# Fewer row tiles transposed on TensorE at the start, with a fully re-drawn issue order for the manual schedule

A Trainium2 kernel in Tile, reviewed for correctness before it was run.

## The reference

~~~python
import numpy as np
import jax
import jax.numpy as jnp
def _softmax(x, axis=-1):
    return jax.nn.softmax(x, axis=axis)
def _gelu(x):
    return jax.nn.gelu(x, approximate=True)
def _silu(x):
    return jax.nn.silu(x)
def _sigmoid(x):
    return jax.nn.sigmoid(x)
def _layernorm(x, axis=-1, eps=1e-05):
    m = jnp.mean(x, axis=axis, keepdims=True)
    v = jnp.var(x, axis=axis, keepdims=True)
    return (x - m) / jnp.sqrt(v + eps)
def _scatter_add(tgt, idx, src, axis=0):
    return tgt.at[idx].add(src)
def _segment_sum(src, seg, n):
    return jax.ops.segment_sum(src, seg, n)
kernel_name = 'mk_cond_resid_d1_seqx_r2_4806c4'
def setup_inputs(seed: int=0):
    np.random.seed(seed)
    _w = jnp.asarray
    def _rec_inputs():
        import jax
        import jax.numpy as jnp
        _rk = jax.random.key(seed)
        x = 0.000341 + 1 * jax.random.normal(jax.random.fold_in(_rk, 1), (4, 1024, 512), jnp.float32)
        _lenS = 1024 - jax.random.randint(jax.random.fold_in(_rk, 7), (4,), 0, max(1, 1024 // 4) + 1, jnp.int32)
        _lenS2 = 1024 - jax.random.randint(jax.random.fold_in(_rk, 8), (4,), 0, max(1, 1024 // 4) + 1, jnp.int32)
        cond_512 = -0.003599 + 1.01223 * jax.random.normal(jax.random.fold_in(_rk, 11), (4, 256), jnp.float32)
        return (x, cond_512)
    x, cond_512 = _rec_inputs()
    def _L0_cond_setup():
        import jax, jax.numpy as jnp
        import numpy as np
        B, L, D = (8, 1024, 512)
        key = jax.random.key(seed)
        k0, k1, k2, k3 = jax.random.split(key, 4)
        hidden0 = jax.random.normal(k0, (B, D // 2), dtype=jnp.float32)
        hidden1 = jax.random.normal(k1, (B, D // 2), dtype=jnp.float32)
        x = jax.random.normal(k2, (B, L, D), dtype=jnp.float32)
        W = jax.random.normal(k3, (3 * D, D), dtype=jnp.float32) * (1.0 / np.sqrt(3 * D))
        b = jnp.zeros((D,), dtype=jnp.float32)
        return {'hidden0': hidden0, 'hidden1': hidden1, 'x': x, 'W': W, 'b': b}
    _L0_cond_all = _L0_cond_setup()
    _L0_cond_in = {k: v for k, v in _L0_cond_all.items() if k in ('W', 'b')}
    del _L0_cond_all
    return {'x': x, 'cond_512': cond_512, 'L0_cond_W': _L0_cond_in['W'], 'L0_cond_b': _L0_cond_in['b']}
def reference(x, cond_512, L0_cond_W, L0_cond_b):
    import jax
    import jax.numpy as jnp
    def _L0_cond_ref(hidden0, hidden1, x, W, b):
        import jax, jax.numpy as jnp
        import numpy as np
        B, L, D = (8, 1024, 512)
        hidden = jnp.concatenate([hidden0, hidden1], axis=-1)
        x_mean = jnp.mean(x, axis=1, keepdims=True)
        ones_L = jnp.ones((1, L, 1), dtype=x.dtype)
        fused = jnp.concatenate([x, x_mean * ones_L, hidden[:, None, :] * ones_L], axis=-1)
        relation = jax.nn.relu(jnp.einsum('bld,do->blo', fused, W) + b)
        return relation
    x = x + _L0_cond_ref(cond_512, cond_512, x, L0_cond_W, L0_cond_b)
    return x
_drawn_inputs = setup_inputs
def setup_inputs(seed=0):
    import zlib
    import numpy as np
    out = dict(_drawn_inputs(seed))
    spreads = {'L0_cond_b': (0.0, 0.1)}
    factors = {}
    for name, (base, spread) in spreads.items():
        noise = np.random.default_rng([zlib.crc32(name.encode()), seed]).standard_normal(out[name].shape)
        drawn = base * np.exp(spread * noise) if base else spread * noise
        out[name] = jnp.asarray(drawn.astype(out[name].dtype))
    for name, factor in factors.items():
        out[name] = (out[name] * factor).astype(out[name].dtype)
    return out
~~~

## The kernel before

This version passed the check below.

~~~python
from contextlib import ExitStack
import concourse.bass as bass
import concourse.tile as tile
from concourse import mybir
from concourse._compat import with_exitstack
from concourse.masks import make_identity
F32 = mybir.dt.float32
F32R = mybir.dt.float32r
BF16 = mybir.dt.bfloat16
AF = mybir.ActivationFunctionType
ALU = mybir.AluOpType
AX = mybir.AxisListType
PSUM = bass.MemoryType.PSUM
WAYS = "KKKKKKKKKKKKBBBBBBBBBBBBBBBBIIII"
ORDER = """
W0@a fill X0.0 X0.1 W1 fill relu fill W2 fill X0.2 fill W3 B fill X0.3 Z4.0 y0.0@d y0.1@a y0.2@p fill T0.0 T0.1 h0.0
T0.2 T0.3 fill wh0r@d h0.1 wh0l@d p0.0.0 wl0r@p l0.0@d h0.2 wl0l@p y1.0@d y1.1@a p0.0.1 h0.3 l0.1@d T1.0 T1.1 T1.2
T1.3 wh1@d h1.0 p0.0.2 l1.0@d h1.1 p0.1.0 p1.0.0 Z4.2 h1.2 p0.1.1 l0.2@d l0.3@d wl1@p p1.0.2 l1.1@d h1.3 p1.0.1 Z4.1
p1.1.0 wh2@a l1.2@d p1.1.1 y2.0@d p0.2.0 wl2@p l1.3@d T2.0 T2.1 T2.2 T2.3 p1.2.0 Z4.3 Z5.0 Z5.2 Z5.1 Z5.3 p0.2.1 h2.0
p2.0.0 p1.2.2 h2.1 h2.2 h2.3 l2.0@d p2.0.1 l2.1@d p2.1 wh3@a p1.3.1 C p1.2.1 V p0.1.2 p1.1.2 l2.2@d wl3@d p1.3.2
y3.0@p T3.1 T3.2 h3.2 l2.3@d h3.1 T4.3 h4.3 p0.2.2 p2.2 T4.1 l3.2@d T4.0 l4.3@p l3.1@d h4.1 p2.3 Z6.3 h4.0 l4.0@d
p0.3.2 Z6.0 ac1@p Z6.2 T3.3 h3.3 Z6.1 p0.3.1 T3.0 h3.0 M0 l3.3@d T4.2 h4.2 l4.2@d p3.1 M1 p4.0 M2 p0.3.0 p4.3 p3.3
T5.3 h5.3 l4.1@d K0@a l3.0@d p3.0 M3 ac0@p t1 Z7.1 T5.2 h5.2 T5.1 t3 T5.0 h5.0 p4.1 p1.3.0 p2.0.2 K2@d l5.0@d Z7.2
K1@a t0 t2 h5.1 g0.0 to0@d l5.1@d p4.2 g0.1 p3.2 d0.0 K3@a p6.0 K4@a Z7.0 p5.0 p6.1 d0.1 l5.2@d Z7.3 g1.0 p7.1 l5.3@d
p6.3 T6.3 h6.3 T6.0 h6.0 p7.2 p6.2 T6.2 h6.2 as0 Z8.3 T6.1 Z9.2 h6.1 l6.3@p p5.3 l6.2@d p5.1 d1.0 p9.3 g2.0 m0.0 m0.1
m0.2 m0.3 p7.0 g1.1 K6@a p8.3 Z8.1 p7.3 K7@a p5.2 K5@d f0 fa0 l6.1@p d1.1 p11.3 d2.0 p8.1 vh0 p10.3 g2.1 p10.1 p11.2
vl0 pb0 bc0@a as1 p8.2 l6.0@d p8.0 d2.1 p9.1 p9.0 p10.2 p9.2 T7.2 h7.2 T7.3 T7.0 Z8.2 l7.2@d p10.0 T7.1 h7.0 p12.2
p11.0 l7.0@d h7.3 l7.3@d p12.3 h7.1 p11.1 K8@a Z8.0 b2@p to1@d m1.0 K10@a m1.1 K9@a b0@p b6@p r6@a g3.0 r2@a b1@p
p13.0 l7.1@p m1.2 b3@p Z9.0 p15.3 p13.1 p14.3 p15.1 r1@a Z10.2 m1.3 p13.2 f1 T8.0 p12.1 r0@a Z9.3 X2.0 T8.1 r3@a p14.1
fa1 Z9.1 vh1 p15.2 T8.3 h8.3 vl1 F1@p Z10.0 F0@d T8.2 h8.0 l8.0@d F2@p d3.0 pb1 h8.1 T9.0 h8.2 X1.1 S0 p12.0 g3.1
p14.0 l8.3@p T9.3 l8.2@d T9.2 X5.0 K11@a l8.1@p bc1@a p13.3 p14.2 F3@p p16.1 h9.3 T9.1 p16.0 p16.3 h9.0 K14 b9@p K13
p18.0 Z11.0 K12 S1 Z10.1 Z10.3 b5@d b4@p h9.1 h9.2 to2@p p18.3 p17.0 as2 m2.0 m2.1 X1.0 m2.2 p19.3 Z11.1 p15.0 F6@p
l9.0@d m2.3 l9.1@d p18.2 d3.1 p19.0 r14@a K15 p19.1 f2 fa2 r13@a l9.3@p l9.2@d Z11.3 p18.1 vh2 vl2 X4.0 p17.2 b10@p
p16.2 p20.3 r5@a p17.3 T10.2 b7@p pb2 r7@a F7@d r10@a T10.1 r4@a Z11.2 b11@p F4@p T10.0 p20.1 F5@p p20.2 S3 S6 h10.2
bc2@a K16 T10.3 K18 h10.0 h10.1 as3 l10.1@p b8@p l10.2@d X3.0 r9@a F9@p p17.1 K17 S5 l10.0@d p19.2 K19 X2.1 X3.1 p20.0
T11.2 r17@a X6.0 h10.3 l10.3@d p21.0 T11.3 p21.2 r11@a r8@a F8@p p21.1 X5.1 h11.3 p22.2 p21.3 S2 h11.2 F11@p F17@p S7
T11.1 r15@a F15@p p24.2 p22.0 K21 r21@a p23.1 X4.1 p22.3 p23.2 S17 p23.0 K20 p25.1 F21@p p25.0 p25.2 F10@d r19@a h11.1
X6.1 T11.0 h11.0 S4 to3@d S8 m3.0 p24.1 S11 X7.1 p23.3 r16@a F16@p m3.1 m3.2 m3.3 l11.3@p p26.2 p24.0 K23 p26.1 S16 f3
fa3 vh3 r23@a p26.0 l11.0@d p24.3 vl3 p22.1 r12@a X7.0 K22 p25.3 r18@d F19@p S19 F13@p S13 pb3 p26.3 p27.3 bc3@a F12@p
r22@a S12 P28 p27.1 K25 p27.2 l11.2@d P30 S9 F18@p p28.2 F14@d S14 S18 S10 r25@a p30.2 l11.1@p K26 p28.0 F25@d S25
P31l p27.0 F23@p S23 r26@a p30.0 K24 r20@d p31.2l F26@p K27 p31.0l r24@a p31.1l P29 p31.3l S15 F20@p p30.3 P31r F31l
S31l S26 F22@d S22 S20 p29.1 p28.1 r27@d p29.0 F24@d S24 F27@p p28.3 p29.3 F28 S21 S28 S27 p30.1 p29.2 F30 S30 p31.1r
F29 S29 p31.0r p31.3r p31.2r F31r S31r
""".split()
@with_exitstack
def kernel_body(
    ctx: ExitStack,
    tc: tile.TileContext,
    x: bass.AP,
    cond: bass.AP,
    W: bass.AP,
    b: bass.AP,
    out: bass.AP,
):
    nc = tc.nc
    B, L, D = x.shape
    H = cond.shape[1]
    P, Q, NQ = 128, 32, 4
    J = D // P
    KH = H // P
    NK = L // P
    NT = B * NK
    LAST = NT - 1
    HALF = D // 2
    S_BUFS, O_BANKS, Z_BUFS, X_SLOTS, PARKS = 14, 5, 3, 6, 12
    E = 4
    UNITS = [(0, 1), (1, 1), (2, 1), (3, 1), (4, 2), (6, 2)] + [(t, 4) for t in range(8, NT, 4)]
    BY_PE = (0, 1, 2, 3)
    Y_PARTS = {0: [(0, 1), (1, 1), (2, 2)], 1: [(0, 2), (2, 2)]}
    X_SLOT = [2, 3, 4, 5, 0, 1, 2, 3]
    X_PARTS = {0: [(0, 1), (1, 1), (2, 1), (3, 1)]}
    W_SLOT, COND_SLOT = 0, 1
    big = ctx.enter_context(tc.tile_pool(name="big", bufs=1))
    banks = ctx.enter_context(tc.tile_pool(name="banks", bufs=1, space=PSUM))
    ctx.enter_context(tc.manual_schedule())
    def sb(name, shape, dtype=F32):
        return big.tile(shape, dtype, name=name)
    xs = [sb(f"x{i}", [P, 4, D]) for i in range(X_SLOTS)]
    zs = [sb(f"z{i}", [P, 4 * NQ, P]) for i in range(Z_BUFS)]
    w_hi = sb("w_hi", [P, J, D], F32R)
    w_lo = sb("w_lo", [P, J, D], F32R)
    w_mean = sb("w_mean", [P, J, D])
    his = [sb(f"hi{i}", [P, D], F32R) for i in range(S_BUFS)]
    los = [sb(f"lo{i}", [P, D], F32R) for i in range(S_BUFS)]
    parks = [sb(f"o{i}", [P, D]) for i in range(PARKS)]
    biases = [sb(f"bias{r}", [P, D]) for r in range(B)]
    wc = sb("wc", [P, KH, D])
    turned = [sb(f"xT{i}", [P, D]) for i in range(2)]
    terms = [sb(f"term{i}", [P, D]) for i in range(2)]
    conds = [sb(f"cond{i}", [P, D]) for i in range(2)]
    fold = sb("fold", [P // 2, D])
    v_acc = sb("v_acc", [P, D], F32R)
    b_sb = sb("b_sb", [P, D])
    c_sb = biases[B - 1][:Q, :H]
    ones = sb("ones", [P, P], F32R)
    warm = sb("warm", [P, P], BF16)
    cT = sb("cT", [P, KH, Q])
    sums = sb("sums", [P, B, J, 6])
    tot = sb("tot", [P, B, J])
    pre = sb("pre", [P, J, 3])
    one = sb("one", [P, 1])
    ident = terms[1][:, :P]
    ps_o = [banks.tile([P, D], F32, name=f"po{i}") for i in range(O_BANKS)]
    ps_x = [banks.tile([P, D], F32, name=f"px{i}") for i in range(2)]
    acc = banks.tile([P, D], F32, name="acc")
    nc_of = {"d": nc.vector, "a": nc.scalar, "p": nc.gpsimd}
    xv = x.rearrange("r (k p) d -> r p k d", p=P)
    ov = out.rearrange("r (k p) d -> r p k d", p=P)
    zv = x.rearrange("r (n t) (i d) -> r i t n d", t=Q, i=NQ)
    Wv = W.rearrange("(s q j e) o -> s j q e o", s=3, j=J, e=E)
    nc.vector.memset(warm, 0.0)
    nc.vector.memset(one, 1.0)
    nc.vector.memset(c_sb, 0.0)
    nc.vector.memset(sums, 0.0)
    make_identity(nc, ident)
    nc.gpsimd.memset(b_sb, 0.0)
    nc.gpsimd.memset(ones.bitcast(F32), 1.0)
    def fill():
        nc.tensor.matmul(
            ps_o[2], lhsT=warm, rhs=warm.rearrange("p (o d) -> p o d", o=1).to_broadcast([P, 4, P]),
            start=True, stop=True,
        )
    tasks = {}
    def task(name):
        def put(f):
            assert name not in tasks, name
            tasks[name] = f
        return put
    def dma(e, **kw):
        (nc.scalar if e == "a" else nc.sync).dma_start(**kw)
    def x_tile(t):
        return xs[X_SLOT[t // 4]][:, t % 4, :]
    unit_of = [u for u, (_, n) in enumerate(UNITS) for _ in range(n)]
    row_units = [[u for u, (t, _) in enumerate(UNITS) if t // NK == r] for r in range(B)]
    place, used = {}, 0
    for u, (t0, n) in enumerate(UNITS):
        for j in range(J):
            place[u, j] = (used + j * n // 4) % S_BUFS, j * n % 4 * P
        used += n
    def z_of(u):
        t0, n = UNITS[u]
        return zs[(t0 // 4 - 1) % Z_BUFS][:, t0 % 4 * NQ : (t0 % 4 + n) * NQ]
    @task("relu")
    def _(e):
        nc.scalar.activation(one, one, AF.Relu)
    for u, (t0, n) in enumerate(UNITS):
        r, k0 = divmod(t0, NK)
        if u in BY_PE:
            continue
        z = z_of(u)
        for i in range(NQ):
            @task(f"Z{u}.{i}")
            def _(e, z=z, r=r, i=i, k0=k0, n=n):
                dma(e, out=z[i * Q : (i + 1) * Q], in_=zv[r, i, :, k0 * NQ : (k0 + n) * NQ, :])
    for j in range(J):
        @task(f"W{j}")
        def _(e, j=j):
            dma(e, out=xs[W_SLOT][:, j], in_=Wv[0, j])
        @task(f"M{j}")
        def _(e, j=j):
            dma(e, out=w_mean[:, j], in_=Wv[1, j])
    @task("V")
    def _(e):
        dma(
            e, out=xs[COND_SLOT].rearrange("p (s k) o -> p s k o", s=2),
            in_=W[2 * D : 3 * D].rearrange("(s p k) o -> p s k o", p=P, k=KH),
        )
    @task("C")
    def _(e):
        dma(e, out=c_sb[:B], in_=cond)
    @task("B")
    def _(e):
        dma(e, out=b_sb[0:1, :], in_=b.rearrange("(o d) -> o d", o=1))
    for g in range(NT // 4):
        for h, (i, n) in enumerate(X_PARTS.get(g, [(0, 2), (2, 2)])):
            @task(f"X{g}.{h}")
            def _(e, g=g, i=i, n=n):
                r, k = divmod(4 * g + i, NK)
                dma(e, out=xs[X_SLOT[g]][:, i : i + n], in_=xv[r, :, k : k + n, :])
    for j in range(J):
        for h, d in (("", slice(0, D)), ("l", slice(0, HALF)), ("r", slice(HALF, D))):
            @task(f"wh{j}{h}")
            def _(e, j=j, d=d):
                src, dst = xs[W_SLOT][:, j, d], w_hi[:, j, d]
                if e == "a":
                    nc.scalar.activation(dst, src, AF.Copy)
                else:
                    nc_of[e].tensor_copy(dst, src)
            @task(f"wl{j}{h}")
            def _(e, j=j, d=d):
                nc_of[e].tensor_tensor(w_lo[:, j, d], xs[W_SLOT][:, j, d], w_hi[:, j, d].bitcast(F32), ALU.subtract)
    def gathered(t):
        return parks[PARKS - 1 - t]
    for t in range(sum(UNITS[u][1] for u in BY_PE)):
        for h, (j0, n) in enumerate(Y_PARTS.get(t, [(0, J)])):
            @task(f"y{t}.{h}")
            def _(e, t=t, j0=j0, n=n):
                dst = gathered(t).rearrange("p (j a e) -> p j a e", j=J, e=E)[:, j0 : j0 + n]
                src = x_tile(t).rearrange("p (a j e) -> p j a e", j=J, e=E)[:, j0 : j0 + n]
                if e == "a":
                    nc.scalar.activation(dst, src, AF.Copy)
                else:
                    nc_of[e].tensor_copy(dst, src)
    for u, (t0, n) in enumerate(UNITS):
        r = t0 // NK
        s = row_units[r].index(u)
        for j in range(J):
            buf, col = place[u, j]
            m = n * P
            if u == 0:
                xT = ((ps_x[0], ps_x[1], ps_o[4], ps_o[4])[j])[:, j % 2 * m : (j % 2 + 1) * m]
            elif u in BY_PE:
                xT = (ps_o[4] if u == 3 and j == 1 else (acc, ps_o[3], ps_x[0], ps_x[1])[j])[:, :m]
            else:
                xT = (turned if j % 2 else ps_x)[j // 2][:, :m]
            @task(f"T{u}.{j}")
            def _(e, u=u, j=j, t0=t0, n=n, xT=xT):
                if u in BY_PE:
                    for i in range(n):
                        v = gathered(t0 + i)[:, j * P : (j + 1) * P]
                        nc.tensor.transpose(xT[:, i * P : (i + 1) * P], v, ident)
                    return
                nc.vector.transpose(
                    xT.rearrange("p (n q e) -> p n q e", q=Q // E, e=E),
                    z_of(u).rearrange("p n (q j e) -> p n j q e", j=J, e=E)[:, :, j],
                )
            @task(f"h{u}.{j}")
            def _(e, r=r, j=j, s=s, xT=xT, buf=buf, col=col, m=m):
                nc.scalar.activation(
                    his[buf][:, col : col + m], xT, AF.Copy, accum_out=sums[:, r, j, s : s + 1]
                )
            @task(f"l{u}.{j}")
            def _(e, xT=xT, buf=buf, col=col, m=m):
                nc_of[e].tensor_tensor(
                    los[buf][:, col : col + m], xT, his[buf][:, col : col + m].bitcast(F32), ALU.subtract
                )
    for q in range(NQ):
        @task(f"t{q}")
        def _(e, q=q):
            nc.vector.transpose(
                cT[q * Q : (q + 1) * Q],
                c_sb.rearrange("r (q a k) -> r q k a", q=NQ, k=KH)[:, q],
            )
    for k in range(KH):
        @task(f"ac{k}")
        def _(e, k=k):
            nc_of[e].tensor_tensor(wc[:, k], xs[COND_SLOT][:, k], xs[COND_SLOT][:, KH + k], ALU.add)
    for r in range(B):
        for k in range(KH):
            @task(f"g{r}.{k}")
            def _(e, r=r, k=k):
                nc.scalar.activation(terms[k], wc[:, k], AF.Copy, scale=cT[:, k, r : r + 1])
            @task(f"d{r}.{k}")
            def _(e, r=r, k=k):
                nc.gpsimd.tensor_tensor(conds[r % 2], conds[r % 2] if k else b_sb, terms[k], ALU.add)
        @task(f"to{r}")
        def _(e, r=r, n=len(row_units[r])):
            on = nc_of[e or "p"]
            add, v = on.tensor_tensor, sums[:, r]
            if n == 6:
                add(pre, v[:, :, :3], v[:, :, 3:6], ALU.add)
                add(pre[:, :, 0], pre[:, :, 0], pre[:, :, 2], ALU.add)
                v = pre
            add(tot[:, r], v[:, :, 0], v[:, :, 1], ALU.add)
            on.tensor_scalar(tot[:, r], tot[:, r], 1.0 / L, None, ALU.mult)
        @task(f"as{r}")
        def _(e, r=r):
            nc.scalar.activation(acc, conds[r % 2], AF.Copy)
        for j in range(J):
            @task(f"m{r}.{j}")
            def _(e, r=r, j=j):
                nc.vector.scalar_tensor_tensor(
                    acc, w_mean[:, j, :], tot[:, r, j : j + 1], acc, ALU.mult, ALU.add
                )
        low, high = slice(0, P // 2), slice(P // 2, P)
        @task(f"f{r}")
        def _(e, low=low, high=high):
            nc.scalar.activation(fold, acc[high], AF.Copy)
        @task(f"fa{r}")
        def _(e, low=low):
            nc.vector.tensor_tensor(acc[low], acc[low], fold, ALU.add)
        @task(f"vh{r}")
        def _(e, low=low):
            nc.scalar.activation(v_acc[low], acc[low], AF.Copy)
        @task(f"vl{r}")
        def _(e, low=low, high=high):
            nc.vector.tensor_tensor(v_acc[high], acc[low], v_acc[low].bitcast(F32), ALU.subtract)
        @task(f"pb{r}")
        def _(e):
            nc.tensor.matmul(acc, lhsT=ones, rhs=v_acc, start=True, stop=True)
        @task(f"bc{r}")
        def _(e, r=r):
            nc.scalar.activation(biases[r], acc, AF.Copy)
    done = []
    def bank(t, h=0):
        return ps_o[(t + h) % O_BANKS]
    def product(t, j, n, h=None):
        u = unit_of[t]
        buf, col = place[u, j]
        a = (his, los, his)[n][buf]
        col += (t - UNITS[u][0]) * P
        m = (w_hi, w_hi, w_lo)[n][:, j]
        v = bank(t, h or 0)
        if h is not None:
            m, v = m[:, h * HALF : (h + 1) * HALF], v[:, :HALF]
        key = (t, h)
        nc.tensor.matmul(
            v, lhsT=a[:, col : col + P], rhs=m, start=WAYS[t] != "I" and key not in done,
            stop=done.count(key) == 3 * J - 1, skip_group_check=True,
        )
        done.append(key)
    for t in range(NT):
        for j in range(J):
            for n in range(3):
                @task(f"p{t}.{j}.{n}")
                def _(e, t=t, j=j, n=n):
                    product(t, j, n)
            @task(f"p{t}.{j}")
            def _(e, t=t, j=j):
                for n in range(3):
                    product(t, j, n)
            for h in range(2):
                @task(f"p{t}.{j}{'lr'[h]}")
                def _(e, t=t, j=j, h=h):
                    for n in range(3):
                        product(t, j, n, h)
    park_of = {t: i % PARKS for i, t in enumerate(t for t in range(NT) if WAYS[t] != "I")}
    for t in range(NT):
        r, k = divmod(t, NK)
        if t == LAST:
            for h in range(2):
                d = slice(h * HALF, (h + 1) * HALF)
                @task(f"P{t}{'lr'[h]}")
                def _(e, t=t, r=r, h=h, d=d):
                    nc.scalar.activation(bank(t, h)[:, :HALF], biases[r][:, d], AF.Copy)
                @task(f"F{t}{'lr'[h]}")
                def _(e, t=t, h=h, d=d):
                    nc.vector.scalar_tensor_tensor(
                        x_tile(t)[:, d], bank(t, h)[:, :HALF], 0.0, x_tile(t)[:, d], ALU.max, ALU.add
                    )
                @task(f"S{t}{'lr'[h]}")
                def _(e, t=t, r=r, k=k, d=d):
                    dma(e, out=ov[r, :, k, d], in_=x_tile(t)[:, d])
            continue
        @task(f"S{t}")
        def _(e, t=t, r=r, k=k):
            dma(e, out=ov[r, :, k, :], in_=x_tile(t))
        if WAYS[t] == "I":
            @task(f"P{t}")
            def _(e, t=t, r=r):
                nc.scalar.activation(bank(t), biases[r], AF.Copy)
            @task(f"F{t}")
            def _(e, t=t):
                nc.vector.scalar_tensor_tensor(x_tile(t), bank(t), 0.0, x_tile(t), ALU.max, ALU.add)
            continue
        o = parks[park_of[t]]
        if WAYS[t] == "K":
            @task(f"K{t}")
            def _(e, t=t, o=o):
                if e == "d":
                    nc.vector.tensor_copy(o, bank(t))
                else:
                    nc.scalar.activation(o, bank(t), AF.Copy)
            @task(f"b{t}")
            def _(e, o=o, r=r):
                nc_of[e].tensor_tensor(o, o, biases[r], ALU.add)
        else:
            @task(f"K{t}")
            def _(e, t=t, o=o, r=r):
                nc.vector.tensor_tensor(o, bank(t), biases[r], ALU.add)
        @task(f"r{t}")
        def _(e, o=o):
            if e == "d":
                nc.vector.tensor_scalar(o, o, 0.0, None, ALU.max)
            else:
                nc.scalar.activation(o, o, AF.Relu)
        @task(f"F{t}")
        def _(e, t=t, o=o):
            if e == "g":
                nc.vector.scalar_tensor_tensor(x_tile(t), o, 0.0, x_tile(t), ALU.max, ALU.add)
            else:
                nc_of[e].tensor_tensor(x_tile(t), o, x_tile(t), ALU.add)
    for name in ORDER:
        if name == "fill":
            fill()
            continue
        name, _, engine = name.partition("@")
        tasks.pop(name)(engine)
_INS = ["x", "cond_512", "L0_cond_W", "L0_cond_b"]
_OUTS = [((4, 1024, 512), "float32")]
def kernel(**inputs):
    import numpy as _np
    import concourse.bacc as _bacc
    import concourse.tile as _tile
    from concourse import mybir as _mybir
    from concourse.bass_utils import run_bass_kernel_spmd as _run
    nc = _bacc.Bacc("TRN2", target_bir_lowering=False, num_devices=1)
    arrays, args = {}, []
    for name in _INS:
        a = _np.ascontiguousarray(inputs[name])
        arrays[f"in_{name}_dram"] = a
        args.append(nc.dram_tensor(f"in_{name}_dram", a.shape, _mybir.dt.from_np(a.dtype), kind="ExternalInput").ap())
    for i, (shape, dtype) in enumerate(_OUTS):
        dt = _mybir.dt.from_np(_np.dtype(dtype))
        args.append(nc.dram_tensor(f"out_{i}_dram", shape, dt, kind="ExternalOutput").ap())
    with _tile.TileContext(nc) as tc:
        kernel_body(tc, *args)
    r = _run(nc, [arrays], core_ids=[0])
    return r.results[0]["out_0_dram"]
~~~

## The change

The change shortens the start of the kernel by leaving only row tiles 0 and 1 to the TensorE transpose path. Tiles 2 and 3 move to the route the later tiles already use: a blocked `Z` load followed by a VectorE transpose. The first x group is then loaded in three parts instead of four, and part two is deferred because only the residual add needs it. `ORDER` is re-drawn around this, so loads, products, bias work and stores interleave more tightly.

~~~diff
--- before.py
+++ after.py
@@ -12,36 +12,36 @@
 AX = mybir.AxisListType
 PSUM = bass.MemoryType.PSUM
 WAYS = "KKKKKKKKKKKKBBBBBBBBBBBBBBBBIIII"
 ORDER = """
-W0@a fill X0.0 X0.1 W1 fill relu fill W2 fill X0.2 fill W3 B fill X0.3 Z4.0 y0.0@d y0.1@a y0.2@p fill T0.0 T0.1 h0.0
-T0.2 T0.3 fill wh0r@d h0.1 wh0l@d p0.0.0 wl0r@p l0.0@d h0.2 wl0l@p y1.0@d y1.1@a p0.0.1 h0.3 l0.1@d T1.0 T1.1 T1.2
-T1.3 wh1@d h1.0 p0.0.2 l1.0@d h1.1 p0.1.0 p1.0.0 Z4.2 h1.2 p0.1.1 l0.2@d l0.3@d wl1@p p1.0.2 l1.1@d h1.3 p1.0.1 Z4.1
-p1.1.0 wh2@a l1.2@d p1.1.1 y2.0@d p0.2.0 wl2@p l1.3@d T2.0 T2.1 T2.2 T2.3 p1.2.0 Z4.3 Z5.0 Z5.2 Z5.1 Z5.3 p0.2.1 h2.0
-p2.0.0 p1.2.2 h2.1 h2.2 h2.3 l2.0@d p2.0.1 l2.1@d p2.1 wh3@a p1.3.1 C p1.2.1 V p0.1.2 p1.1.2 l2.2@d wl3@d p1.3.2
-y3.0@p T3.1 T3.2 h3.2 l2.3@d h3.1 T4.3 h4.3 p0.2.2 p2.2 T4.1 l3.2@d T4.0 l4.3@p l3.1@d h4.1 p2.3 Z6.3 h4.0 l4.0@d
-p0.3.2 Z6.0 ac1@p Z6.2 T3.3 h3.3 Z6.1 p0.3.1 T3.0 h3.0 M0 l3.3@d T4.2 h4.2 l4.2@d p3.1 M1 p4.0 M2 p0.3.0 p4.3 p3.3
-T5.3 h5.3 l4.1@d K0@a l3.0@d p3.0 M3 ac0@p t1 Z7.1 T5.2 h5.2 T5.1 t3 T5.0 h5.0 p4.1 p1.3.0 p2.0.2 K2@d l5.0@d Z7.2
-K1@a t0 t2 h5.1 g0.0 to0@d l5.1@d p4.2 g0.1 p3.2 d0.0 K3@a p6.0 K4@a Z7.0 p5.0 p6.1 d0.1 l5.2@d Z7.3 g1.0 p7.1 l5.3@d
-p6.3 T6.3 h6.3 T6.0 h6.0 p7.2 p6.2 T6.2 h6.2 as0 Z8.3 T6.1 Z9.2 h6.1 l6.3@p p5.3 l6.2@d p5.1 d1.0 p9.3 g2.0 m0.0 m0.1
-m0.2 m0.3 p7.0 g1.1 K6@a p8.3 Z8.1 p7.3 K7@a p5.2 K5@d f0 fa0 l6.1@p d1.1 p11.3 d2.0 p8.1 vh0 p10.3 g2.1 p10.1 p11.2
-vl0 pb0 bc0@a as1 p8.2 l6.0@d p8.0 d2.1 p9.1 p9.0 p10.2 p9.2 T7.2 h7.2 T7.3 T7.0 Z8.2 l7.2@d p10.0 T7.1 h7.0 p12.2
-p11.0 l7.0@d h7.3 l7.3@d p12.3 h7.1 p11.1 K8@a Z8.0 b2@p to1@d m1.0 K10@a m1.1 K9@a b0@p b6@p r6@a g3.0 r2@a b1@p
-p13.0 l7.1@p m1.2 b3@p Z9.0 p15.3 p13.1 p14.3 p15.1 r1@a Z10.2 m1.3 p13.2 f1 T8.0 p12.1 r0@a Z9.3 X2.0 T8.1 r3@a p14.1
-fa1 Z9.1 vh1 p15.2 T8.3 h8.3 vl1 F1@p Z10.0 F0@d T8.2 h8.0 l8.0@d F2@p d3.0 pb1 h8.1 T9.0 h8.2 X1.1 S0 p12.0 g3.1
-p14.0 l8.3@p T9.3 l8.2@d T9.2 X5.0 K11@a l8.1@p bc1@a p13.3 p14.2 F3@p p16.1 h9.3 T9.1 p16.0 p16.3 h9.0 K14 b9@p K13
-p18.0 Z11.0 K12 S1 Z10.1 Z10.3 b5@d b4@p h9.1 h9.2 to2@p p18.3 p17.0 as2 m2.0 m2.1 X1.0 m2.2 p19.3 Z11.1 p15.0 F6@p
-l9.0@d m2.3 l9.1@d p18.2 d3.1 p19.0 r14@a K15 p19.1 f2 fa2 r13@a l9.3@p l9.2@d Z11.3 p18.1 vh2 vl2 X4.0 p17.2 b10@p
-p16.2 p20.3 r5@a p17.3 T10.2 b7@p pb2 r7@a F7@d r10@a T10.1 r4@a Z11.2 b11@p F4@p T10.0 p20.1 F5@p p20.2 S3 S6 h10.2
-bc2@a K16 T10.3 K18 h10.0 h10.1 as3 l10.1@p b8@p l10.2@d X3.0 r9@a F9@p p17.1 K17 S5 l10.0@d p19.2 K19 X2.1 X3.1 p20.0
-T11.2 r17@a X6.0 h10.3 l10.3@d p21.0 T11.3 p21.2 r11@a r8@a F8@p p21.1 X5.1 h11.3 p22.2 p21.3 S2 h11.2 F11@p F17@p S7
-T11.1 r15@a F15@p p24.2 p22.0 K21 r21@a p23.1 X4.1 p22.3 p23.2 S17 p23.0 K20 p25.1 F21@p p25.0 p25.2 F10@d r19@a h11.1
-X6.1 T11.0 h11.0 S4 to3@d S8 m3.0 p24.1 S11 X7.1 p23.3 r16@a F16@p m3.1 m3.2 m3.3 l11.3@p p26.2 p24.0 K23 p26.1 S16 f3
-fa3 vh3 r23@a p26.0 l11.0@d p24.3 vl3 p22.1 r12@a X7.0 K22 p25.3 r18@d F19@p S19 F13@p S13 pb3 p26.3 p27.3 bc3@a F12@p
-r22@a S12 P28 p27.1 K25 p27.2 l11.2@d P30 S9 F18@p p28.2 F14@d S14 S18 S10 r25@a p30.2 l11.1@p K26 p28.0 F25@d S25
-P31l p27.0 F23@p S23 r26@a p30.0 K24 r20@d p31.2l F26@p K27 p31.0l r24@a p31.1l P29 p31.3l S15 F20@p p30.3 P31r F31l
-S31l S26 F22@d S22 S20 p29.1 p28.1 r27@d p29.0 F24@d S24 F27@p p28.3 p29.3 F28 S21 S28 S27 p30.1 p29.2 F30 S30 p31.1r
-F29 S29 p31.0r p31.3r p31.2r F31r S31r
+W0@a fill X0.0 X0.1 W1 fill relu fill W2 fill Z2.0 fill W3 fill Z2.2 Z2.1 Z2.3 y0.0@d y0.1@a y0.2@p fill T0.0 T0.1
+h0.0 T0.2 T0.3 fill wh0r@d h0.1 wh0l@d p0.0.0 wl0r@p l0.0@d h0.2 wl0l@p y1.0@d y1.1@a p0.0.1 h0.3 l0.1@d T1.0 T1.1
+T1.2 T1.3 wh1@d h1.0 p0.0.2 l1.0@d h1.1 p0.1.0 p1.0.0 Z3.0 h1.2 p0.1.1 l0.2@d l0.3@d wl1@p p1.0.2 l1.1@d h1.3 p1.0.1
+Z3.2 p1.1.0 wh2@a l1.2@d p1.1.1 Z3.1 p0.2.0 wl2@p l1.3@d p1.2.0 p0.2.1 Z3.3 wh3@a p1.2.1 p0.1.2 p1.1.2 wl3@d p0.3.0
+p1.3.0 p0.3.1 p1.3.1 Z4.0 p0.2.2 p1.2.2 T2.0 h2.0 T2.3 p0.3.2 p1.3.2 h2.3 l2.0@d T2.1 l2.3@p h2.1 T2.2 l2.1@d h2.2
+l2.2@d Z4.2 Z4.1 Z4.3 C V B p2.0 T3.0 h3.0 T3.3 h3.3 p2.3 p2.1 l3.0@d l3.3@p T3.1 h3.1 p2.2 T3.2 h3.2 l3.1@d p3.0
+l3.2@d p3.3 p3.1 p3.2 K0@a T4.0 h4.0 T4.3 h4.3 K1@a l4.0@d T4.1 l4.3@p h4.1 T4.2 l4.1@d h4.2 l4.2@d Z5.0 Z5.2 Z5.1
+Z5.3 Z6.0 Z6.2 p4.0 p4.3 p5.0 K2@d t3 M1 p5.3 M0 t2 T5.0 h5.0 T5.3 p4.1 l5.0@d h5.3 T5.1 p5.1 l5.3@p h5.1 T5.2 M2 p4.2
+M3 l5.1@d h5.2 p5.2 l5.2@d K3@d ac0@p Z6.1 t0 p6.0 t1 Z6.3 ac1@d g0.0 p6.3 p7.0 d0.0 Z7.0 g0.1 p7.3 d0.1 g1.0 p6.1
+K4@a Z7.2 T6.1 T6.3 d1.0 T6.2 K5@a Z7.1 T6.0 to0@p as0 g1.1 h6.1 p7.1 Z7.3 m0.0 g2.0 l6.1@p m0.1 p6.2 Z8.0 h6.2 m0.2
+p7.2 m0.3 h6.3 Z8.2 Z8.1 Z8.3 X0.2 X1.0 X1.1 K6@a p8.1 l6.3@p l6.2@d h6.0 p10.1 f0 d1.1 p9.1 fa0 p10.3 l6.0@d vh0 d2.0
+p8.2 g2.1 vl0 p11.2 K7@a T7.3 d2.1 p11.3 T7.2 h7.3 p8.0 T7.0 l7.3@p T7.1 Z10.0 X2.0 Z10.2 pb0 p10.0 bc0@a h7.0 p10.2
+b1@p h7.1 l7.0@d p9.3 h7.2 b2@d p9.0 as1 to1 p9.2 r1@a l7.1@p l7.2@d p12.3 r2@a m1.0 K9@a p8.3 F1@p S1 Z10.1 X3.0
+Z10.3 T8.3 p11.0 T8.1 h8.3 p12.2 b0@p m1.1 h8.1 p12.0 T8.2 K8@a p12.1 b3@p g3.0 T8.0 p11.1 K10@a m1.2 h8.2 d3.0 p13.1
+m1.3 h8.0 p14.0 l8.0@d f1 b4@p p13.3 r0@a l8.2@d p14.1 r3@a T9.2 l8.3@p p15.0 fa1 p13.0 T9.0 vh1 F2@p S2 Z11.0 X2.1
+Z11.2 p15.1 K11@a vl1 p13.2 F0@d S0 Z11.1 b6@p p15.2 T9.3 pb1 l8.1@p p14.3 bc1@a as2 p14.2 K13 F3@p r6@a p16.0 K12
+h9.3 p15.3 K14 h9.2 l9.3@p T9.1 p17.0 b5@d h9.1 p19.3 b9@p h9.0 p17.3 r4@a l9.0@d p19.2 to2 g3.1 l9.2@d F4@p S4 Z11.3
+X3.1 S3 p16.2 r5@a m2.0 p18.3 K15 b8@p p18.2 m2.1 p16.3 d3.1 m2.2 p19.0 m2.3 p18.1 F5@p S5 X5.0 T10.0 p16.1 f2 fa2
+p20.3 b11@p T10.3 p17.2 vh2 h10.0 vl2 p17.1 F6@p S6 X4.0 X4.1 h10.3 T10.2 p19.1 l9.1@d b7@p p20.0 pb2 p18.0 bc2@a
+l10.3@p h10.2 p20.2 K17 r7@a p20.1 K16 as3 F7@p S7 X7.0 X6.1 X5.1 p22.2 T10.1 l10.0@d p21.3 h10.1 T11.0 r8@a p21.1
+l10.1@p K19 r11@a p22.1 r9@a l10.2@d b10@p p22.0 r14@a K18 p21.2 r13@a T11.1 h11.0 p24.2 F13@p S13 T11.2 h11.1 p24.1
+T11.3 h11.2 F8@p F9@d S9 S8 X6.0 p21.0 r15@a p24.0 r10@a F11@p S11 X7.1 K20 h11.3 p22.3 K21 r17@a p23.1 to3 r21@a
+p23.0 F10@p S10 m3.0 r18@a p23.3 r20@a m3.1 p26.1 l11.3@p m3.2 p25.0 K22 F21@p S21 p23.2 m3.3 r22@a p26.2 F15@p S15 f3
+p24.3 r12@a fa3 p27.3 F17@p S17 K23 vh3 p25.1 r16@a vl3 p25.2 r19@a F16@p S16 r23@a p26.0 l11.0@d p25.3 F19@p S19 pb3
+p26.3 bc3@a F12@p S12 P28 p27.1 K25 p27.2 l11.2@d P30 F18@p p28.2 F14@d S14 S18 r25@a p30.2 l11.1@p K26 p28.0 F25@d
+S25 P31l p27.0 F23@p S23 r26@a p30.0 K24 p31.2l F26@p K27 p31.0l r24@a p31.1l P29 p31.3l F20@p p30.3 P31r F31l S31l
+S26 F22@d S22 S20 p29.1 p28.1 r27@d p29.0 F24@d S24 F27@p p28.3 p29.3 F28 S28 S27 p30.1 p29.2 F30 S30 p31.1r F29 S29
+p31.0r p31.3r p31.2r F31r S31r
 """.split()
 @with_exitstack
 def kernel_body(
     ctx: ExitStack,
@@ -64,12 +64,12 @@
     HALF = D // 2
     S_BUFS, O_BANKS, Z_BUFS, X_SLOTS, PARKS = 14, 5, 3, 6, 12
     E = 4
     UNITS = [(0, 1), (1, 1), (2, 1), (3, 1), (4, 2), (6, 2)] + [(t, 4) for t in range(8, NT, 4)]
-    BY_PE = (0, 1, 2, 3)
+    BY_PE = (0, 1)
     Y_PARTS = {0: [(0, 1), (1, 1), (2, 2)], 1: [(0, 2), (2, 2)]}
     X_SLOT = [2, 3, 4, 5, 0, 1, 2, 3]
-    X_PARTS = {0: [(0, 1), (1, 1), (2, 1), (3, 1)]}
+    X_PARTS = {0: [(0, 1), (1, 1), (2, 2)]}
     W_SLOT, COND_SLOT = 0, 1
     big = ctx.enter_context(tc.tile_pool(name="big", bufs=1))
     banks = ctx.enter_context(tc.tile_pool(name="banks", bufs=1, space=PSUM))
     ctx.enter_context(tc.manual_schedule())
@@ -209,9 +209,9 @@
             m = n * P
             if u == 0:
                 xT = ((ps_x[0], ps_x[1], ps_o[4], ps_o[4])[j])[:, j % 2 * m : (j % 2 + 1) * m]
             elif u in BY_PE:
-                xT = (ps_o[4] if u == 3 and j == 1 else (acc, ps_o[3], ps_x[0], ps_x[1])[j])[:, :m]
+                xT = (acc, ps_o[3], ps_x[0], ps_x[1])[j][:, :m]
             else:
                 xT = (turned if j % 2 else ps_x)[j // 2][:, :m]
             @task(f"T{u}.{j}")
             def _(e, u=u, j=j, t0=t0, n=n, xT=xT):
~~~

## The check

The check is the build for the chip, then a run in the instruction-level simulator with its race detector on. The run must end, and the outputs must be finite and agree with the reference within bounds. The ways it can end:

A. it passes
B. a data race: two accesses to the same memory (SBUF, PSUM or DRAM) that nothing orders, a PSUM bank conflict among them
C. a semaphore race: a wait that different increments can meet, or an increment or clear that is not ordered with a wait and can change what the wait sees
D. deadlock or hang: instructions wait on each other for ever, whether the build finds the cycle, the simulator stops, or the run times out
E. NaN or inf turns up in an output or on the way
F. wrong values: finite, but they differ from the reference by more than the check allows
G. a read of memory that was never written or still holds another tile's data, or an access out of bounds
H. the build refuses the kernel: no space, an operand or instruction that the hardware rules do not allow, or a check of the builder such as low-precision accumulation
I. the chip stops the program with an error

## The review, before the run

The kernel runs under `tc.manual_schedule()`, and each name in `ORDER` emits its task through `tasks.pop(name)(engine)`. Tile orders accesses by the sequence in which they are emitted. The risk is therefore not a missing semaphore. It is a name that is absent, repeated, or placed on the wrong side of a reuse. Nothing checks that `tasks` is empty at the end, so the loop over `ORDER` passes over an omitted task silently.

**New geometry.** For units 2 and 3, `(t0 // 4 - 1) % Z_BUFS` is -1 % 3 = 2, with chunks 8:12 and 12:16 of `zs[2]`. All of `Z2.*` and `Z3.*` come before T2 and T3, and `Z7.*` (also `zs[2]`) comes after `T3.2`. The shapes match. `gathered` now needs only parks 11 and 10. `X0.3` is gone from both `X_PARTS` and `ORDER`. Safe.

**PSUM banks.** Tile t+5 must start after K of tile t. Checked: `K0@a` before `p5.0`, `K3@d` before `p8.1`, `K8@a` before `p13.1`, `K13` before `p18.3`, `K16` before `p21.3`. T1.1 in `ps_o[3]` is consumed long before `p3.0`. The preloads P28 to P31 follow K23 to K27. Safe.

**hi/lo ring of 14.** Checked: `h7.3` (buffer 1) after all of p1, `h9.3` (buffer 9) after `p11.1`, `h10.3` (buffer 13) after `p15.1`, `h11.2` (buffer 2) after `p18.0`. Safe.

**Transposed tiles.** Each T follows the `l` that last read the same `ps_x` or `turned` tile. Every `l…@p` from unit 2 onward has odd j, so GpSimd reads `turned` in SBUF and never PSUM. Safe.

**Bias chain.** `g0.1` overwrites `ident` after the last TensorE transpose. `d2.0` follows `as0`, and `d3.0` follows `as1`. The acc steps as, m, f, fa, vh, vl, pb, bc stay in order for each row. `to0` follows every h of units 0 to 5. Safe.

**x slots and parks.** X4 follows `wl3@d`, X5 follows ac0 and ac1, X6 and X7 follow S0 to S7. `K12` follows `F0@d`. All 32 tiles have their products, relu, add and store. Safe.

**Z loads, the least trusted place.** Listed by unit, the new `ORDER` has Z2, Z3, Z4, Z5, Z6, Z7, Z8, Z10 and Z11, four parts each. No `Z9.0`, `Z9.1`, `Z9.2` or `Z9.3` appears anywhere. The old order had all four.

Unit 9 is `(20, 4)`, and `z_of(9)` is `zs[(5 - 1) % 3]` = `zs[1]`. The only other unit on that buffer is unit 6, tiles 8 to 11, loaded by `Z6.*`. T9.0 to T9.3 are still issued, so they transpose the unit 6 data a second time.

The bytes were written, are finite, and belong to the same pool tile. The simulator therefore sees no uninitialised or released memory, and Tile orders the reads normally after Z6. There is no race and no hang.

**Effect.** Products 20 to 23 use x from row 1, tokens 0 to 511, in place of row 2, tokens 512 to 1023. The residual still comes from the correct `X5` load. The x part of the projection has variance about 512/1536, a deviation near 0.6, so these four tiles are wrong by amounts of order one. `h9.*` also feeds `sums` for row 2, so `to2` gives a wrong mean. That shifts the pre-relu bias of all eight tiles of row 2 by roughly 0.02. Neither can fit inside a sensible tolerance.

**Build.** No name is popped twice and none is unknown, so no KeyError arises. Leftover entries such as `wh1l` were already tolerated.

A 2%, B 1%, C 0.5%, D 0.5%, E 0.5%, F 93%, G 1.5%, H 0.5%, I 0.5%.

Forecast: F

## The result

The version gave wrong values.

~~~text
output 0 (4, 1024, 512): relative error 1.550e-01 (under 2e-2 is asked for); farthest at (2, 533, 382): -0.7050099968910217 for 2.506594181060791
~~~

## The repair

A later version passed the same check. Against the failing version:

~~~diff
--- before.py
+++ after.py
@@ -23,24 +23,24 @@
 Z5.3 Z6.0 Z6.2 p4.0 p4.3 p5.0 K2@d t3 M1 p5.3 M0 t2 T5.0 h5.0 T5.3 p4.1 l5.0@d h5.3 T5.1 p5.1 l5.3@p h5.1 T5.2 M2 p4.2
 M3 l5.1@d h5.2 p5.2 l5.2@d K3@d ac0@p Z6.1 t0 p6.0 t1 Z6.3 ac1@d g0.0 p6.3 p7.0 d0.0 Z7.0 g0.1 p7.3 d0.1 g1.0 p6.1
 K4@a Z7.2 T6.1 T6.3 d1.0 T6.2 K5@a Z7.1 T6.0 to0@p as0 g1.1 h6.1 p7.1 Z7.3 m0.0 g2.0 l6.1@p m0.1 p6.2 Z8.0 h6.2 m0.2
-p7.2 m0.3 h6.3 Z8.2 Z8.1 Z8.3 X0.2 X1.0 X1.1 K6@a p8.1 l6.3@p l6.2@d h6.0 p10.1 f0 d1.1 p9.1 fa0 p10.3 l6.0@d vh0 d2.0
-p8.2 g2.1 vl0 p11.2 K7@a T7.3 d2.1 p11.3 T7.2 h7.3 p8.0 T7.0 l7.3@p T7.1 Z10.0 X2.0 Z10.2 pb0 p10.0 bc0@a h7.0 p10.2
-b1@p h7.1 l7.0@d p9.3 h7.2 b2@d p9.0 as1 to1 p9.2 r1@a l7.1@p l7.2@d p12.3 r2@a m1.0 K9@a p8.3 F1@p S1 Z10.1 X3.0
-Z10.3 T8.3 p11.0 T8.1 h8.3 p12.2 b0@p m1.1 h8.1 p12.0 T8.2 K8@a p12.1 b3@p g3.0 T8.0 p11.1 K10@a m1.2 h8.2 d3.0 p13.1
-m1.3 h8.0 p14.0 l8.0@d f1 b4@p p13.3 r0@a l8.2@d p14.1 r3@a T9.2 l8.3@p p15.0 fa1 p13.0 T9.0 vh1 F2@p S2 Z11.0 X2.1
-Z11.2 p15.1 K11@a vl1 p13.2 F0@d S0 Z11.1 b6@p p15.2 T9.3 pb1 l8.1@p p14.3 bc1@a as2 p14.2 K13 F3@p r6@a p16.0 K12
-h9.3 p15.3 K14 h9.2 l9.3@p T9.1 p17.0 b5@d h9.1 p19.3 b9@p h9.0 p17.3 r4@a l9.0@d p19.2 to2 g3.1 l9.2@d F4@p S4 Z11.3
-X3.1 S3 p16.2 r5@a m2.0 p18.3 K15 b8@p p18.2 m2.1 p16.3 d3.1 m2.2 p19.0 m2.3 p18.1 F5@p S5 X5.0 T10.0 p16.1 f2 fa2
-p20.3 b11@p T10.3 p17.2 vh2 h10.0 vl2 p17.1 F6@p S6 X4.0 X4.1 h10.3 T10.2 p19.1 l9.1@d b7@p p20.0 pb2 p18.0 bc2@a
-l10.3@p h10.2 p20.2 K17 r7@a p20.1 K16 as3 F7@p S7 X7.0 X6.1 X5.1 p22.2 T10.1 l10.0@d p21.3 h10.1 T11.0 r8@a p21.1
-l10.1@p K19 r11@a p22.1 r9@a l10.2@d b10@p p22.0 r14@a K18 p21.2 r13@a T11.1 h11.0 p24.2 F13@p S13 T11.2 h11.1 p24.1
-T11.3 h11.2 F8@p F9@d S9 S8 X6.0 p21.0 r15@a p24.0 r10@a F11@p S11 X7.1 K20 h11.3 p22.3 K21 r17@a p23.1 to3 r21@a
-p23.0 F10@p S10 m3.0 r18@a p23.3 r20@a m3.1 p26.1 l11.3@p m3.2 p25.0 K22 F21@p S21 p23.2 m3.3 r22@a p26.2 F15@p S15 f3
-p24.3 r12@a fa3 p27.3 F17@p S17 K23 vh3 p25.1 r16@a vl3 p25.2 r19@a F16@p S16 r23@a p26.0 l11.0@d p25.3 F19@p S19 pb3
-p26.3 bc3@a F12@p S12 P28 p27.1 K25 p27.2 l11.2@d P30 F18@p p28.2 F14@d S14 S18 r25@a p30.2 l11.1@p K26 p28.0 F25@d
-S25 P31l p27.0 F23@p S23 r26@a p30.0 K24 p31.2l F26@p K27 p31.0l r24@a p31.1l P29 p31.3l F20@p p30.3 P31r F31l S31l
-S26 F22@d S22 S20 p29.1 p28.1 r27@d p29.0 F24@d S24 F27@p p28.3 p29.3 F28 S28 S27 p30.1 p29.2 F30 S30 p31.1r F29 S29
-p31.0r p31.3r p31.2r F31r S31r
+p7.2 m0.3 h6.3 Z8.2 Z8.1 Z8.3 X0.2 K6@a Z9.0 Z9.2 X1.0 Z9.1 Z9.3 X1.1 p8.1 l6.3@p l6.2@d h6.0 p10.1 f0 d1.1 p9.1 fa0
+p10.3 l6.0@d vh0 d2.0 p8.2 g2.1 vl0 p11.2 K7@a T7.3 d2.1 p11.3 T7.2 h7.3 p8.0 T7.0 l7.3@p T7.1 Z10.0 X2.0 Z10.2 pb0
+p10.0 bc0@a h7.0 p10.2 b1@p h7.1 l7.0@d p9.3 h7.2 b2@d p9.0 as1 to1 p9.2 r1@a l7.1@p l7.2@d p12.3 r2@a m1.0 K9@a p8.3
+F1@p S1 Z10.1 X3.0 Z10.3 T8.3 p11.0 T8.1 h8.3 p12.2 b0@p m1.1 h8.1 p12.0 T8.2 K8@a p12.1 b3@p g3.0 T8.0 p11.1 K10@a
+m1.2 h8.2 d3.0 p13.1 m1.3 h8.0 p14.0 l8.0@d f1 b4@p p13.3 r0@a l8.2@d p14.1 r3@a T9.2 l8.3@p p15.0 fa1 p13.0 T9.0 vh1
+F2@p S2 Z11.0 X2.1 Z11.2 p15.1 K11@a vl1 p13.2 F0@d S0 Z11.1 b6@p p15.2 T9.3 pb1 l8.1@p p14.3 bc1@a as2 p14.2 K13 F3@p
+r6@a p16.0 K12 h9.3 p15.3 K14 h9.2 l9.3@p T9.1 p17.0 b5@d h9.1 p19.3 b9@p h9.0 p17.3 r4@a l9.0@d p19.2 to2 g3.1 l9.2@d
+F4@p S4 Z11.3 X3.1 S3 p16.2 r5@a m2.0 p18.3 K15 b8@p p18.2 m2.1 p16.3 d3.1 m2.2 p19.0 m2.3 p18.1 F5@p S5 X5.0 T10.0
+p16.1 f2 fa2 p20.3 b11@p T10.3 p17.2 vh2 h10.0 vl2 p17.1 F6@p S6 X4.0 X4.1 h10.3 T10.2 p19.1 l9.1@d b7@p p20.0 pb2
+p18.0 bc2@a l10.3@p h10.2 p20.2 K17 r7@a p20.1 K16 as3 F7@p S7 X7.0 X6.1 X5.1 p22.2 T10.1 l10.0@d p21.3 h10.1 T11.0
+r8@a p21.1 l10.1@p K19 r11@a p22.1 r9@a l10.2@d b10@p p22.0 r14@a K18 p21.2 r13@a T11.1 h11.0 p24.2 F13@p S13 T11.2
+h11.1 p24.1 T11.3 h11.2 F8@p F9@d S9 S8 X6.0 p21.0 r15@a p24.0 r10@a F11@p S11 X7.1 K20 h11.3 p22.3 K21 r17@a p23.1
+to3 r21@a p23.0 F10@p S10 m3.0 r18@a p23.3 r20@a m3.1 p26.1 l11.3@p m3.2 p25.0 K22 F21@p S21 p23.2 m3.3 r22@a p26.2
+F15@p S15 f3 p24.3 r12@a fa3 p27.3 F17@p S17 K23 vh3 p25.1 r16@a vl3 p25.2 r19@a F16@p S16 r23@a p26.0 l11.0@d p25.3
+F19@p S19 pb3 p26.3 bc3@a F12@p S12 P28 p27.1 K25 p27.2 l11.2@d P30 F18@p p28.2 F14@d S14 S18 r25@a p30.2 l11.1@p K26
+p28.0 F25@d S25 P31l p27.0 F23@p S23 r26@a p30.0 K24 p31.2l F26@p K27 p31.0l r24@a p31.1l P29 p31.3l F20@p p30.3 P31r
+F31l S31l S26 F22@d S22 S20 p29.1 p28.1 r27@d p29.0 F24@d S24 F27@p p28.3 p29.3 F28 S28 S27 p30.1 p29.2 F30 S30 p31.1r
+F29 S29 p31.0r p31.3r p31.2r F31r S31r
 """.split()
 @with_exitstack
 def kernel_body(
~~~

## Why

**The fault.** The failing `ORDER` contains no `Z9.0`, `Z9.1`, `Z9.2` or `Z9.3`; the passing version before it had all four. The tasks are still registered by the loop over `UNITS`. However, a task emits instructions only when `tasks.pop(name)(engine)` reaches its name, so the four loads of unit 9 never enter the program.

**What ran instead.** Unit 9 is `(20, 4)`: row 2, `k0` = 4, tokens 512 to 1023. `z_of` gives `zs[(20 // 4 - 1) % 3]`, which is `zs[1]`. Unit 6, `(8, 4)`, gives `(8 // 4 - 1) % 3` = 1, the same tile. No other unit uses it. `Z6.*` loaded it with row 1, tokens 0 to 511, and T6 read it.

T9.0 to T9.3 are still in `ORDER` and transpose those bytes again. `h9.*` and `l9.*` split them into hi and lo, and products 20 to 23 multiply them. Tiles 20 to 23 therefore hold the x projection of tiles 8 to 11, with row 2's bias and the correct residual from `X5`. `to2` also takes its mean from the wrong sums.

**Matching the message.** The farthest element is (2, 533, 382). Token 533 is in block 4 of row 2, which is tile 20. The two printed values differ by 3.21, which fits a correct residual with the relu term present on one side and absent on the other.

The size fits too, if "relative error" is a ratio of norms. The pre-relu variance is about 1/3 from x, 1/3 from the conditioning and 0.01 from the bias. Replacing only the x part leaves a correlation near 0.51 and a mean squared relu difference near 0.26. Over 4 of 32 tiles, against an output mean square near 1.34, this gives about 0.156. The tool printed 1.550e-01.

**Why nothing objected earlier.** The stale bytes were written, finite and in the same pool tile, and T9 is ordered after Z6. No race, unwritten read or bounds rule is broken. The builder never asks whether `tasks` still holds required names.

**The repair.** It adds the four names: `X0.2 K6@a Z9.0 Z9.2 X1.0 Z9.1 Z9.3 X1.1 p8.1`. They stand after `T6.0`, the last reader of unit 6's data, and before `T9.2`, the first reader of unit 9's. Both sides of the buffer reuse are therefore in the right order. This cures the fault; it does not silence the check.

Moving `K6@a` ahead of `X1.0` is incidental: it writes `parks[6]` from a PSUM bank, while `X1.*` load `xs[3]`. The other changed lines are the same names wrapped differently.

**Not settled.** The output names only one element, so the share due to the wrong row 2 mean is not separated. Neither the definition of the relative error nor the order of the two printed values is given.

## On a chip

The fault would do the same harm on a chip: the four loads are simply not in the program, so the VectorE transposes would read unit 6's bytes and tiles 20 to 23 would come out finite and wrong with no error. This rests on the kernel's code; no chip run is shown.

## The review in hindsight

The forecast was right, and so was the cause. The deciding step was listing the load names by unit and finding that "No `Z9.0`, `Z9.1`, `Z9.2` or `Z9.3` appears anywhere", then computing that unit 6 is the only other user of `zs[1]`. That second step separated wrong values from a read of unwritten memory: the tile already held finite data that the same pool tile owned.

One claim goes too far, if the relative error is a ratio of norms. "Neither can fit inside a sensible tolerance" covers the wrong mean as well as the wrong products. Taken alone, a bias shift of about 0.02 on the eight tiles of row 2 passes the relu about half the time. As a ratio of norms over the whole output, that is roughly 0.006, below the 2e-2 bound. The four wrong tiles carry the failure; the mean shift by itself would probably have passed unseen. This estimate is not run.

## What to carry to other kernels

When a hand-written issue list is re-drawn, compare the set of names with the set the code registers before studying their order; a missing load raises no error here, because its consumer finds older, finite data in the same buffer. Where some registered tasks are alternatives and may stay unused, assert on the kinds that must all run, for example that no `Z` or `X` name remains in `tasks` after the loop (not run). For each reused buffer, pair every reader with its own load, not just with some earlier write.
